# A change to a kernel

A Trainium2 kernel in raw Bass. Each change is traced through the code before it is run; then its result is given, and at the end why.

## The inputs

The reference program's inputs, by name, type and shape:

~~~text
L0_attn_x: float32 [1, 4096, 256]
L0_attn_Wq: float32 [256, 256]
L0_attn_bq: float32 [256]
L0_attn_Wk: float32 [256, 256]
L0_attn_bk: float32 [256]
L0_attn_Wv: float32 [256, 256]
L0_attn_bv: float32 [256]
L0_attn_Wo: float32 [256, 256]
L0_attn_bo: float32 [256]
L0_ffn_wqkv: float32 [2, 256, 1536]
L0_ffn_q_scale: float32 [2, 64]
L0_ffn_k_scale: float32 [2, 64]
L0_ffn_wo: float32 [2, 512, 256]
L0_ffn_ln_g: float32 [2, 256]
L0_ffn_ln_b: float32 [2, 256]
L0_ffn_w1: float32 [2, 256, 1364]
L0_ffn_b1: float32 [2, 1364]
L0_ffn_w2: float32 [2, 682, 256]
L0_ffn_b2: float32 [2, 256]
~~~

## The kernel

This version passes the check below. Parts that the changes do not touch are left out, as marked.

~~~python
import math
from contextlib import ExitStack, contextmanager
# ... lines 3 to 8 stand in the diff
ACT = mybir.ActivationFunctionType
AX = mybir.AxisListType
P = 128
S = 4096
E = 256
NT = S // P
C = 512
NC = S // C
TPC = C // P
EC = E // P
EPS = 1e-5
MASKED = -1e30
H, D = 16, 16
GH = 4
G = H // GH
DV = D + 1
NPART = 2
KQ = 3 * D
KM = KQ + NPART
ROWS = 64
VW = 32
VALL = (H - 1) * DV + VW
NPRE = 4
LH, LD = 8, 64
INNER = LH * LD
DEPTH = 2
HID = E * 4 * 2 // 3
HC = (HID + P - 1) // P
HP = HC * P
def repeat(eng, n, body):
    body(0)
    with eng.Fori(1, n) as c:
        body(c)
def upto(eng, s, n):
    if not isinstance(n, int) or n > 0:
        eng.wait_ge(s, n)
@contextmanager
def semaphores(nc, prefix=""):
    taken = []
    def sem(name):
        taken.append(nc.alloc_semaphore(prefix + name))
        return taken[-1]
# ... lines 51 to 57 left out
def project(nc, X, kst, qst, vall, consts, x, w_qkv, b_cols, b_v, cos, sin, ident, identb, mask_k, mask_q, k_parts, q_parts):
    with ExitStack() as ctx:
        def sb(name, shape, dt=F32):
            return ctx.enter_context(nc.sbuf_tensor(name, shape, dt))
        sem = ctx.enter_context(semaphores(nc, "p_"))
        id_sb, id_b, mk_sb, mq_sb = consts
# ... lines 64 to 81 left out
        parts = sb("pparts", [P, 2, 2 * NPART, C], F32R)
# ... lines 83 to 98 left out
        def _(sp):
# ... lines 100 to 105 left out
            def preload(c):
                for u in range(2):
                    sp.wait_ge(parts_out[u], 16 * 4 * (c + 1))
                load_k_block(sp, kst[0], k_parts, 0, c, pre_in)
                load_q_block(sp, qst[c], q_parts, 0, c, pre_in)
# ... lines 111 to 119 left out
            for dst, src in ((id_b, identb), (mk_sb, mask_k), (mq_sb, mask_q)):
# ... lines 121 to 124 left out
            for r in range(2):
                sp.dma_start(kst[0][ROWS * r + KQ:ROWS * r + KM, :, :].rearrange("a p (b n) -> a (p b) n", n=P).bitcast(F32),
# ... lines 127 to 151 left out
        def _(pool):
            def inverse(c):
                cols = slice(c * TPC, (c + 1) * TPC)
                pool.wait_ge(aggr_done, (c + 1) * TPC)
                pool.tensor_scalar(ve[:, cols], mv[:, cols, 1], EPS, None, ALU.add).then_inc(ve_done, 1)
# ... lines 157 to 163 left out
            pool.memset(kst[0][:, 0, :].bitcast(F32), 0.0).then_inc(kst_null, 1)
            inverse(0)
            pool.memset(kst[0][:, 1, :].bitcast(F32), 0.0).then_inc(kst_null, 1)
            inverse(1)
            for i in range(NPRE):
                pool.memset(qst[i][:, :, :].bitcast(F32), 0.0).then_inc(qst_null, 1)
            for c in range(NC):
                if c + 2 < NC:
                    inverse(c + 2)
                for u in range(2):
                    k = 2 * c + u
                    for s in range(2):
# ... lines 176 to 182 left out
                        pool.tensor_tensor(rot[:, u, s, :], t[:, u, 2 * s, :], t[:, u, 2 * s + 1, :],
                                           (ALU.subtract, ALU.add)[s]).then_inc(rot_done, 1)
                    for s in range(2 - u):
                        pool.wait_ge(rot_done, 2 * k + s + 1)
                        pool.wait_ge(hi_done, 2 * k + s + 1)
                        pool.tensor_tensor(parts[:, u, 2 + s, :], rot[:, u, s, :], parts[:, u, s, :].bitcast(F32), ALU.subtract
                                           ).then_inc(lo_pool, 1)
        @block.scalar
        def _(act):
# ... lines 192 to 234 left out
        def _(pe):
            def turn(c):
# ... lines 237 to 244 left out
            turn(0)
            pe.wait_ge(wh_done, 1)
            pe.wait_ge(wl_done, 1)
            for c in range(NC):
                b = c % 2
                for u in range(2):
# ... lines 251 to 260 left out
                    if u == 0 and c + 1 < NC:
                        turn(c + 1)
# ... lines 263 to 276 left out
        def _(dve):
# ... lines 278 to 292 left out
            def low(c):
                for e in range(EC):
                    dve.wait_ge(xh_done, c * EC + e + 1)
                    dve.tensor_tensor(xl[:, c % 2, e, :], ps_t[:, e, :], xh[:, c % 2, e, :].bitcast(F32), ALU.subtract
                                      ).then_inc(xl_done, 1)
            def rope(c, u):
                b = c % 2
                k = 2 * c + u
                for s in range(2):
                    dve.wait_ge(p_done, 2 * k + s + 1)
                    if u == 0 and s == 0:
                        dve.wait_ge(cs_in[b], 32 * (c // 2 + 1))
                    if c > 0:
                        dve.wait_ge(rot_done, 2 * (k - 2) + 2)
                    for i in range(2):
                        dve.scalar_tensor_tensor(out=t[:, u, s + 2 * i, :], in0=ps_p[u][:, s, :],
                                                 scalar=bc_sb[:, 2 * u + s:2 * u + s + 1], in1=cs[:, b, i ^ s, :],
                                                 op0=ALU.add, op1=ALU.mult).then_inc(rope_done, 1)
            def low_last(c):
                dve.wait_ge(rot_done, 4 * c + 4)
                dve.wait_ge(hi_done, 4 * c + 4)
                dve.tensor_tensor(parts[:, 1, 3, :], rot[:, 1, 1, :], parts[:, 1, 1, :].bitcast(F32), ALU.subtract
                                  ).then_inc(lo_dve, 1)
            measure(0)
            center(0)
            dve.wait_ge(wh_done, 1)
            dve.tensor_tensor(w_l[:, :, :], w_f[:, :, :], w_h[:, :, :].bitcast(F32), ALU.subtract).then_inc(wl_done, 1)
            measure(1)
            low(0)
            dve.wait_ge(bvh_done, 1)
            dve.tensor_tensor(bv_l[:, :], bv_sb[:, :], bv_h[:, :].bitcast(F32), ALU.subtract).then_inc(bvl_done, 1)
            dve.wait_ge(id_in, 32)
            dve.wait_ge(bvl_done, 1)
            dve.tensor_scalar(bv_l[:, :], bv_l[:, :], id_sb[:, 1:2], None, ALU.mult).then_inc(bvs_done, 1)
            dve.wait_ge(bvs_done, 1)
            dve.scalar_tensor_tensor(out=bv_m[:, :], in0=bv_h[:, :].bitcast(F32), scalar=id_sb[:, 0:1], in1=bv_l[:, :],
                                     op0=ALU.mult, op1=ALU.add).then_inc(bvm_done, 1)
            center(1)
            measure(2)
            for c in range(NC):
                rope(c, 0)
                if c > 0:
                    low_last(c - 1)
                if c + 1 < NC:
                    low(c + 1)
                if c + 2 < NC:
                    center(c + 2)
                rope(c, 1)
                if c + 3 < NC:
# ... lines 342 to 348 stand in the diff
    total = marks[-1]
    need = [0.0] * total
    for t in range(total):
        need[t] = float(max([marks[b] for b in range(len(order)) if starts[b] - AHEAD <= t]))
    for t in range(total - 2, -1, -1):
        need[t] = max(need[t], need[t + 1] - (1.25 if t < sum(sizes[:NC]) else 1.0))
# ... lines 355 to 374 stand in the diff
                turned += 1
            todo = []
        plan.append((b, todo))
    return first, plan
def load_k_block(eng, kst, k_parts, g, j, done):
    cols = slice(j * C, (j + 1) * C)
    kh = k_parts[g * GH:(g + 1) * GH, :, :, cols].rearrange("(p x) t d n -> x (t d) p n", x=2)
    for x in range(2):
        eng.dma_start(kst[ROWS * x:ROWS * x + 2 * D, :, cols].bitcast(F32), kh[x]).then_inc(done, 16)
        eng.dma_start(kst[ROWS * x + 2 * D:ROWS * x + KQ, :, cols].bitcast(F32), kh[x, 0:D]).then_inc(done, 16)
def load_q_block(eng, qst, q_parts, g, j, done):
    qh = q_parts[g * GH:(g + 1) * GH, :, :, j * C:(j + 1) * C].rearrange("(p x) t d n -> x (t d) p n", x=2)
    for x in range(2):
        eng.dma_start(qst[ROWS * x:ROWS * x + D, :, :].bitcast(F32), qh[x, 0:D]).then_inc(done, 16)
        eng.dma_start(qst[ROWS * x + D:ROWS * x + KQ, :, :].bitcast(F32), qh[x]).then_inc(done, 16)
def global_attention(nc, kst, qst, vall, consts, k_parts, q_parts, o_raw):
    with ExitStack() as ctx:
        def sb(name, shape, dt=F32):
            return ctx.enter_context(nc.sbuf_tensor(name, shape, dt))
        sem = ctx.enter_context(semaphores(nc))
        PAIRS = GH // 2
        QR, MR, SR, PR = 8, 2, 3, 3
        id_f, id_b, mk_sb, mq_sb = consts
        kst = kst + [sb("kst1", [P, PAIRS, S], F32R)]
        qst = qst + [sb(f"qst{i}", [P, PAIRS, C], F32R) for i in range(NPRE, QR)]
        one = sb("gone", [P, P])
        probs = sb("probs", [P, PR, GH, C])
# ... lines 402 to 409 stand in the diff
        ps_o = ctx.enter_context(nc.psum_tensor("ps_o", [P, C], F32))
        one_set, q_null, k_null, one_in = sem("g_one_set"), sem("g_q_null"), sem("g_k_null"), sem("g_one_in")
        zero_set = sem("g_zero_set")
        k_in = [[sem(f"g_k_in{h}_{j}") for j in range(NC)] for h in range(2)]
        q_in = [sem(f"g_q_in{i}") for i in range(QR)]
        m_in = [sem(f"g_m_in{i}") for i in range(QR)]
        max_scored = sem("g_max_scored")
        max_read = sem("g_max_read")
        negm_done = sem("g_negm_done")
        m1_done = sem("g_m1_done")
        split_done = sem("g_split_done")
        turned = sem("g_turned")
        mrow_done = sem("g_mrow_done")
        scored = sem("g_scored")
        exp_done = sem("g_exp_done")
        pv_done = sem("g_pv_done")
# ... lines 426 to 431 stand in the diff
        steps = [(b, g, j, i) for b, (g, j) in enumerate(order) for i in range(TPC * (j + 1))]
        NSTEP = len(steps)
        last_step = {st[0]: s for s, st in enumerate(steps)}
        stream = first + [u for _, todo in plan for u in todo]
# ... lines 436 to 441 stand in the diff
        def q_slot(b):
            return b % QR
        def q_use(b):
            return b // QR + 1
        def q_loads(b):
            return q_use(b) - (q_slot(b) < NPRE)
        def k_loads(g, j):
            return g // 2 + 1 - (g % 2 == 0 and j < NPRE)
        block = ctx.enter_context(nc.Block())
        def load_k(eng, g, j):
            load_k_block(eng, kst[g % 2], k_parts, g, j, k_in[g % 2][j])
        @block.sync
        def _(sp):
            def load_q(b):
                g, j = order[b]
                load_q_block(sp, qst[q_slot(b)], q_parts, g, j, q_in[q_slot(b)])
            for b in range(NPRE, QR):
                load_k(sp, 0, b)
                sp.wait_ge(q_null, b - NPRE + 1)
                load_q(b)
            sp.wait_ge(one_set, 1)
            sp.wait_ge(k_null, 1)
            for x in range(2):
                sp.dma_start(kst[1][ROWS * x + KQ:ROWS * x + KM, :, :].rearrange("a p (b n) -> a (p b) n", n=P).bitcast(F32),
                             one[:, :]).then_inc(one_in, 16)
            for j in range(NC):
                load_k(sp, 1, j)
            for _, kind, b in events:
                if kind == 0:
                    sp.wait_ge(mrow_done, b + 1)
# ... lines 472 to 478 stand in the diff
                    if b + QR < NB:
                        load_q(b + QR)
            for i in range(2):
                sp.wait_ge(o_out[i], 16 * (NB // 2))
        @block.gpsimd
        def _(pool):
            pool.memset(zero[:, :], 0.0).then_inc(zero_set, 1)
            for i in range(NPRE, QR):
# ... lines 487 to 503 stand in the diff
                act.wait_ge(pv_done, 2 * last_step[b] + 2)
                if b >= 2:
                    act.wait_ge(o_out[b % 2], 16 * (b // 2))
                act.activation(o_sb[:, b % 2, :], ps_o[:, :], ACT.Copy).then_inc(o_done, 1)
            queue = []
            for s, (b, g, j, i) in enumerate(steps):
                off = max(0, i - TPC * j) * P
                if s >= PR:
                    act.wait_ge(pv_done, 2 * (s - PR) + 2)
                for h in range(GH):
                    n = GH * s + h
                    act.wait_ge(scored, n + 1)
                    act.activation(probs[:, s % PR, h, off:C], sslots[n % SR][:, off:C], ACT.Exp, scale=float(D) ** -0.5
                                   ).then_inc(exp_done, 1)
                if i == 0 and b > 0:
                    take_sums(b - 1)
                    if b % NC == 0 and b // NC + 1 < G:
                        queue = [(b // NC + 1, jj) for jj in range(NC)]
                elif queue:
                    load_k(act, *queue.pop(0))
            take_sums(NB - 1)
        @block.vector
        def _(dve):
            dve.memset(ps_o[:, :], 0.0).then_inc(o_zero, 1)
            for unit in stream:
                b = unit[1]
                g, j = order[b]
                slot = mslots[place[unit] % MR]
                if unit[0] == "max":
                    _, _, a, hp, cc = unit
                    n = max_at[unit]
                    width = P * (a + 1) if cc == j else C
                    dve.wait_ge(max_scored, n + 1)
                    h = a * GH + 2 * hp
                    dve.tensor_reduce(mp[b % 2][:, h:h + 2, cc:cc + 1], slot[:, :, 0:width], AX.X, ALU.max).then_inc(max_read, 1)
                    if n + 1 == max_last[b]:
                        dve.wait_ge(max_read, n + 1)
                        if b >= 2:
                            dve.wait_ge(split_done, b - 1)
                        dve.tensor_reduce(negm[:, b % 2, :], mp[b % 2][:, :, 0:j + 1], AX.X, ALU.max, negate=True
                                          ).then_inc(negm_done, 1)
                else:
# ... lines 546 to 552 stand in the diff
            seen_k = set()
            seen_q = set()
            def need_k(g, j):
                for jj in range(j + 1):
                    if (g, jj) not in seen_k:
                        seen_k.add((g, jj))
                        if g == 1 and jj == 0:
                            pe.wait_ge(one_in, 32)
                        if k_loads(g, jj):
                            pe.wait_ge(k_in[g % 2][jj], 16 * 4 * k_loads(g, jj))
            def do(unit):
                b = unit[1]
                g, j = order[b]
                n = place[unit]
                slot = mslots[n % MR]
                if n >= MR:
                    old = stream[n - MR]
                    if old[0] == "max":
                        pe.wait_ge(max_read, max_at[old] + 1)
                    else:
                        pe.wait_ge(mrow_done, old[1] + 1)
                if unit[0] == "max":
                    _, _, a, hp, cc = unit
                    if b not in seen_q:
                        seen_q.add(b)
                        if q_loads(b):
                            pe.wait_ge(q_in[q_slot(b)], 16 * 4 * q_loads(b))
                    need_k(g, cc)
                    width = P * (a + 1) if cc == j else C
                    for x in range(2):
                        rows = slice(ROWS * x, ROWS * x + ROWS)
                        last = pe.matmul(slot[:, x, 0:width], qst[q_slot(b)][rows, hp, a * P:(a + 1) * P],
                                         kst[g % 2][rows, hp, cc * C:cc * C + width], start=True, stop=True)
                    if cc == j:
                        for x in range(2):
                            last = pe.matmul(slot[:, x, a * P:width], id_b[:, :], mq_sb[:, :], start=False, stop=True,
                                             skip_group_check=True)
# ... lines 590 to 621 stand in the diff
                if half == 0:
# ... lines 623 to 628 stand in the diff
                    last = pe.matmul(ps_o[32 * h:32 * h + VW, lo:hi], vall[:, i, (g * GH + h) * DV:(g * GH + h) * DV + VW],
                                     probs[:, s % PR, h, lo:hi], start=(i == 0 and half == 0), stop=(s == last_step[b]),
                                     tile_position=(0, 32 * h), skip_group_check=True)
                last.then_inc(pv_done, 1)
            for unit in first:
                do(unit)
            score(0, 0)
# ... lines 636 to 649 stand in the diff
        def sb(name, shape, dt=F32):
            return ctx.enter_context(nc.sbuf_tensor(name, shape, dt))
        sem = ctx.enter_context(semaphores(nc))
        HH = H // 2
        wo_sb = sb("owo", [P, 2, E])
        bo_sb = sb("obo", [P, E])
        id_sb = sb("oid", [P, P])
        sel = sb("osel", [P, P, D])
        den = sb("oden", [P, C])
        rec = sb("orec", [P, C])
        raw = sb("oraw", [P, 2, S])
        on = sb("oon", [P, 2, 2, C])
        Y = sb("oy", [P, NT, E])
        ps_d = [ctx.enter_context(nc.psum_tensor(f"ops_d{i}", [P, C], F32)) for i in range(4)]
        ps_y = [ctx.enter_context(nc.psum_tensor(f"ops_y{i}", [P, 2, E], F32)) for i in range(4)]
        id_in, const_in, den_in = sem("o_id_in"), sem("o_const_in"), sem("o_den_in")
        raw_in = [sem(f"o_raw_in{c}") for c in range(NC)]
        sel_done = sem("o_sel_done")
        rec_done = sem("o_rec_done")
        bc_done = sem("o_bc_done")
        on_done = sem("o_on_done")
        y_done = sem("o_y_done")
        y_out = sem("o_y_out")
        y_stored = sem("o_y_stored")
        block = ctx.enter_context(nc.Block())
        @block.sync
        def _(sp):
            sp.dma_start(id_sb[:, :], ident).then_inc(id_in, 16)
            for c in range(NC):
                sp.dma_start(den[H * c:H * c + H, :], o_raw[:, c, D::32, :]).then_inc(den_in, 16)
            sp.dma_start(wo_sb[:, :, :], w_o).then_inc(const_in, 16)
            sp.dma_start(bo_sb[:, :], b_o).then_inc(const_in, 16)
            for c in range(NC):
                for g in range(G):
                    at = (g % 2) * GH * D
                    sp.dma_start(raw[at:at + GH * D, g // 2, c * C:(c + 1) * C],
                                 o_raw[g, c, :, :].rearrange("(h d) n -> h d n", d=32)[:, 0:D, :]).then_inc(raw_in[c], 16)
            for c in range(NC):
                sp.wait_ge(y_out, 2 * c + 2)
                sp.dma_start(y_rows[:, c * TPC:(c + 1) * TPC, :], Y[:, c * TPC:(c + 1) * TPC, :]).then_inc(y_stored, 16)
            sp.wait_ge(y_stored, 16 * NC)
        @block.scalar
        def _(act):
# ... lines 693 to 696 left out
        def _(pe):
# ... lines 698 to 723 left out
        def _(dve):
# ... lines 725 to 727 left out
            def weigh(c):
                dve.wait_ge(raw_in[c], 16 * G)
                for e in range(2):
                    n = 2 * c + e
                    dve.wait_ge(bc_done, n + 1)
                    if c >= 2:
                        dve.wait_ge(y_done, 2 * (c - 1))
                    dve.tensor_tensor(on[:, c % 2, e, :], raw[:, e, c * C:(c + 1) * C], ps_d[n % 4][:, :], ALU.mult).then_inc(on_done, 1)
            weigh(0)
            for c in range(NC):
                if c + 1 < NC:
                    weigh(c + 1)
                for b in range(2):
                    n = 2 * c + b
                    dve.wait_ge(y_done, n + 1)
                    dve.tensor_tensor(Y[:, TPC * c + 2 * b:TPC * c + 2 * b + 2, :], ps_y[n % 4][:, :, :],
                                      bo_sb[:, :].rearrange("p (o e) -> p o e", o=1).broadcast_to([P, 2, E]), ALU.add).then_inc(y_out, 1)
def local_attention_layer(nc, layer, X, w_qkv, w_o, rope, scale_cols, ident, identb, window_mask):
    with ExitStack() as ctx:
        def sb(name, shape, dt=F32):
            return ctx.enter_context(nc.sbuf_tensor(f"a{layer}_{name}", shape, dt))
        sem = ctx.enter_context(semaphores(nc, f"a{layer}_"))
        def psum(name, shape):
            return ctx.enter_context(nc.psum_tensor(f"a{layer}_{name}", shape, F32))
# ... lines 752 to 754 left out
        RW, PR, VR = 6, 4, 10
# ... lines 756 to 780 left out
        negm = sb("negm", [P, 2, RW * P], F32R)
        PT = sb("PT", [P, PR, 4, 2 * N2])
# ... lines 783 to 794 left out
        (xt_done, hh_done, hl_done, p_done, sq_done, rope_done, rot_done, ss_done, sse_done, sst_done, ssc_done, rn_done, rnx_done,
         bc_done, nrm_done, v_done, vc_done, s1_done, max_done, mh_done, ml_done, mt_done, nm_done, s2_done, exp_done,
# ... lines 797 to 812 left out
        def _(sp):
# ... lines 814 to 824 left out
        def _(pool):
# ... lines 826 to 829 left out
            def low_part(p, q):
                if live(p):
# ... lines 832 to 834 left out
                    pool.tensor_tensor(oT_lo[:, 2 * q:2 * q + 2, :].rearrange("p a b -> p (a b)"),
                                       on[:, 2 * q:2 * q + 2, :].rearrange("p a b -> p (a b)"),
                                       oT_hi[:, 2 * q:2 * q + 2, :].rearrange("p a b -> p (a b)").bitcast(F32), ALU.subtract
                                       ).then_inc(olo_done, 1)
            for k in range(NI + 4):
                low_part(k - 4, 1)
                if live(k):
                    for g in range(4):
# ... lines 843 to 846 left out
                        pool.tensor_tensor(rot[:, g, :, :].rearrange("p a b -> p (a b)"),
                                           t[:, n % 2, 0, :, :].rearrange("p a b -> p (a b)"),
                                           t[:, n % 2, 1, :, :].rearrange("p a b -> p (a b)"), ALU.add).then_inc(rot_done, 1)
# ... lines 850 to 856 left out
        def _(act):
# ... lines 858 to 863 left out
            def weights(kb):
                for b in range(2):
                    act.wait_ge(s2_done, kb + 1)
                    if b == 0 and kb >= PR:
                        act.wait_ge(av_done, 2 * (last_pair(kb - PR) + 1))
                    w = N2 if kb + 1 < NT else P
                    act.activation(PT[:, kb % PR, 2 * b:2 * b + 2, :].rearrange("p i (q c) -> p i q c", q=2)[:, :, :, 0:w],
                                   SU[:, 2 * b:2 * b + 2, :].rearrange("p i (q c) -> p i q c", q=2)[:, :, :, 0:w],
                                   ACT.Exp).then_inc(exp_done, 1)
            def turn_max(w):
# ... lines 874 to 876 left out
                act.activation(negm[:, :, (w % RW) * P:(w % RW + 1) * P], B7[:, 0:N2].rearrange("p (q c) -> p q c", q=2), ACT.Copy
# ... lines 878 to 937 left out
        def _(pe):
# ... lines 939 to 942 left out
            def mask_unit():
                for i in range(4):
                    pe.matmul(SU[:, i, :], idb_sb[:, :], mask[:, :], start=True, stop=False, skip_group_check=True)
            def score_max(w):
                if w >= 1:
                    pe.wait_ge(max_done, 2 * w)
                if w >= 3:
                    pe.wait_ge(exp_done, 2 * (w - 2))
                mask_unit()
                a = (w % RW) * P
                for q in range(2):
                    pe.wait_ge(nrm_done, 2 * (w // 2) + q + 1)
                    for d in range(2):
                        for at, off, n in (spans(w - 1, 2) if w else [(0, P, P)]):
                            for i in range(4):
                                rows = slice(32 * i, 32 * i + 32)
                                last = pe.matmul(SU[:, i, q * N2 + off:q * N2 + off + n], QK[rows, 4 * q + d, a:a + P],
                                                 QK[rows, 4 * q + 2 + d, at:at + n], start=False, stop=(d == 1),
                                                 tile_position=(32 * i, 0), skip_group_check=True)
                last.then_inc(s1_done, 1)
            def score_turned(kb):
                pe.wait_ge(max_done, 2 * min(kb + 3, NT))
                if kb >= 1:
                    pe.wait_ge(exp_done, 2 * kb)
# ... lines 967 to 970 left out
                for q in range(2):
                    for at, off, n in runs:
                        for i in range(4):
                            rows = slice(32 * i, 32 * i + 32)
                            pe.matmul(SU[:, i, q * N2 + off:q * N2 + off + n], row1[rows, :], negm[rows, q, at:at + n],
                                      start=False, stop=False, tile_position=(32 * i, 0), skip_group_check=True)
                for q in range(2):
                    for d in range(2):
                        for at, off, n in runs:
                            for i in range(4):
                                rows = slice(32 * i, 32 * i + 32)
                                last = pe.matmul(SU[:, i, q * N2 + off:q * N2 + off + n], QK[rows, 4 * q + 2 + d, a:a + P],
                                                 QK[rows, 4 * q + d, at:at + n], start=False, stop=(d == 1),
                                                 tile_position=(32 * i, 0), skip_group_check=True)
# ... lines 985 to 1013 left out
            def values(n):
# ... lines 1015 to 1019 left out
                else:
# ... lines 1021 to 1024 left out
                    elif k >= 1:
# ... lines 1026 to 1031 left out
            def weigh(p, q):
                k = p + 3
                pe.wait_ge(rope_done, 4 * (4 * min(k, NI - 1) + 2 + q + 1))
                if k >= NI:
                    pe.wait_ge(nrm_done, 2 * NI)
                if p >= 1:
                    pe.wait_ge(on_done, 2 * (p - 1) + q + 1)
                if q == 0:
                    pe.wait_ge(exp_done, 2 * (2 * p + 2))
                    pe.wait_ge(vc_done, 2 * p + 2)
                    pe.wait_ge(nm_done, min(2 * k - 1, NT))
                else:
                    pe.wait_ge(ssc_done, min(k + 1, NI))
                    if p >= 1:
                        pe.wait_ge(x2_done, p)
                sums = (B7, B6)[q]
                parts = [(kb, pc, oc, n) for kb, pc, oc, n in ((2 * p - 1, P, 0, P), (2 * p, 0, 0, N2), (2 * p + 1, 0, P, P))
                         if kb >= 0]
                for d in range(3):
                    for j, (kb, pc, oc, n) in enumerate(parts):
                        for i in range(4):
                            h = 4 * q + i
                            out = BP[q][32 * i:32 * i + 32, d, oc:oc + n] if d < 2 else sums[32 * i:32 * i + 32, oc:oc + n]
                            v = V[:, kb % VR, h * LD + HQ * d:h * LD + HQ * d + HQ] if d < 2 else ones[:, :]
                            last = pe.matmul(out, v, PT[:, kb % PR, i, q * N2 + pc:q * N2 + pc + n],
                                             start=(d != 1 and j == 0), stop=(j == len(parts) - 1),
                                             tile_position=(0, 32 * i), skip_group_check=True)
                last.then_inc(av_done, 1)
            for k in range(NI + 4):
# ... lines 1061 to 1072 left out
                if live(k - 4):
                    weigh(k - 4, 1)
# ... lines 1075 to 1115 left out
                if live(k):
                    pe.wait_ge(sq_done, 4 * k + 4)
                    pe.wait_ge(vc_done, 2 * k + 2)
                    for d in range(2):
                        for g in range(4):
                            last = pe.matmul(B6[32 * g:32 * g + 32, 0:N2], blocks[:, :], sq[:, g, d, :], start=(d == 0),
                                             stop=(d == 1), tile_position=(0, 32 * g), skip_group_check=True)
# ... lines 1123 to 1130 left out
                if live(k - 3):
                    weigh(k - 3, 0)
        @block.vector
        def _(dve):
# ... lines 1135 to 1141 left out
            dve.tensor_tensor(wq_lo[:, :, :].rearrange("p a b -> p (a b)"), stage[:, 0:EC * 3 * INNER],
                              wq_hi[:, :, :].rearrange("p a b -> p (a b)").bitcast(F32), ALU.subtract).then_inc(wl_done, 1)
# ... lines 1144 to 1146 left out
            dve.tensor_tensor(wo_lo[:, :, :].rearrange("p a b -> p (a b)"), stage[:, 0:OC * E],
                              wo_hi[:, :, :].rearrange("p a b -> p (a b)").bitcast(F32), ALU.subtract).then_inc(wl_done, 1)
            dve.wait_ge(nsc_done, 1)
            dve.wait_ge(set_done, 10)
            def row_max(w):
# ... lines 1152 to 1166 left out
                dve.scalar_tensor_tensor(out=lo, in0=mx[:, w % 2, :, :], scalar=-1.0, in1=hi.bitcast(F32),
                                         op0=ALU.mult, op1=ALU.subtract).then_inc(ml_done, 1)
            def turn(k, g):
# ... lines 1170 to 1194 left out
            for k in range(NI + 4):
                if win(2 * k - 3):
                    row_max(2 * k - 3)
                if live(k):
# ... lines 1199 to 1206 left out
                    dve.tensor_tensor(hT_lo[:, k % 2, :, 1:N2 + 1], B7[:, :].rearrange("p (e n) -> p e n", e=EC),
                                      hT_hi[:, k % 2, :, 1:N2 + 1].bitcast(F32), ALU.subtract).then_inc(hl_done, 1)
# ... lines 1209 to 1221 left out
                if live(k - 4):
# ... lines 1223 to 1225 left out
                    dve.tensor_tensor(xt, B6[:, :], xt, ALU.add).then_inc(x2_done, 1)
                if live(k):
                    turn(k, 0)
                    turn(k, 1)
                if win(2 * k - 2):
                    row_max(2 * k - 2)
                if live(k):
                    turn(k, 2)
                    turn(k, 3)
# ... lines 1235 to 1240 left out
def mlp_layer(nc, layer, X, w_1, w_2, b_1, ln_cols, b_2, ident, shift, carry):
    with ExitStack() as ctx:
        def sb(name, shape, dt=F32):
            return ctx.enter_context(nc.sbuf_tensor(f"m{layer}_{name}", shape, dt))
        sem = ctx.enter_context(semaphores(nc, f"m{layer}_"))
        def psum(name, shape):
            return ctx.enter_context(nc.psum_tensor(f"m{layer}_{name}", shape, F32))
# ... lines 1248 to 1279 left out
        def slots(eng, slot):
            slot(0)
            with eng.Fori(1, NC) as k:
                slot(k)
            slot(NC)
# ... lines 1285 to 1290 left out
        def _(sp):
# ... lines 1292 to 1298 left out
        def _(pool):
            pool.memset(half[:, :], -0.5).then_inc(half_set, 1)
            pool.wait_ge(half_set, 1)
            def slot(k):
# ... lines 1303 to 1306 left out
                if live(k - 1):
                    c = k - 1
                    for m in range(HC):
# ... lines 1310 to 1312 left out
                        pool.tensor_tensor(u_lo[:, m, :], uf[:, m % 2, :], u_hi[:, m, :].bitcast(F32), ALU.subtract
                                           ).then_inc(ul_done, 1)
            slots(pool, slot)
        @block.scalar
        def _(act):
# ... lines 1318 to 1322 left out
            def slot(k):
# ... lines 1324 to 1339 left out
            slots(act, slot)
        @block.tensor
        def _(pe):
# ... lines 1343 to 1345 left out
            def slot(k):
                if live(k):
                    upto(pe, hn_done, 2 * TPC * k)
                    for a in range(TPC):
                        first = isinstance(k, int) and k == 0 and a == 0
                        last = pe.matmul(bank_sh[:, a, :], sh_sb[:, :], tile(k, a)[:, :, P:E], start=True, stop=first)
                        if not first:
# ... lines 1353 to 1355 left out
                if live(c):
                    pe.wait_ge(hlo_done, c * EC + EC)
                    pe.wait_ge(hhi_done, c * EC + EC)
                    for m in range(HC):
                        for side in range(2):
# ... lines 1361 to 1364 left out
                            elif n == 0:
# ... lines 1366 to 1390 left out
            slots(pe, slot)
        @block.vector
        def _(dve):
            for i, (hi, lo, s, n) in enumerate(((w1_hi, w1_lo, w1_in, EC * 2 * HP), (w2_hi, w2_lo, w2_in, HC * E))):
                dve.wait_ge(wh_done, i + 1)
                dve.tensor_tensor(lo[:, :, :].rearrange("p a b -> p (a b)"), stage[:, 0:n],
                                  hi[:, :, :].rearrange("p a b -> p (a b)").bitcast(F32), ALU.subtract).then_inc(wl_done, 1)
            dve.wait_ge(const_in, 6 * 16)
            def slot(k):
                c = k - 1
                if live(k):
# ... lines 1402 to 1411 left out
                    dve.tensor_scalar(ve[:, :], mv[:, :, 1], EPS, None, ALU.add).then_inc(ve_done, 1)
                    dve.wait_ge(rs_done, k + 1)
                    upto(dve, th_done, k * EC)
                    for a in range(TPC):
                        dve.tensor_scalar(hn[:, a, 0:P], tile(k, a)[:, :, 0:P].rearrange("p a e -> p (a e)"), mv[:, a, 0:1],
                                          rstd[:, a:a + 1], ALU.subtract, ALU.mult).then_inc(hn_done, 1)
                        dve.tensor_scalar(hn[:, a, P:E], bank_sh[:, a, :], mv[:, a, 0:1],
                                          rstd[:, a:a + 1], ALU.subtract, ALU.mult).then_inc(hn_done, 1)
                if live(c):
                    upto(dve, x3_done, c * TPC)
                    for a in range(TPC):
                        dve.tensor_tensor(xb[:, a, :], tile(c, a).rearrange("p a e -> p (a e)"), b2_sb[:, :], ALU.add
                                          ).then_inc(xb_done, 1)
                    for m in range(HC):
# ... lines 1426 to 1432 left out
                        dve.scalar_tensor_tensor(out=uf[:, m % 2, :], in0=bank_u[(2 * m + 1) % UR][:, :],
                                                 scalar=b1_sb[:, m:m + 1], in1=gl[:, m % 2, :], op0=ALU.add, op1=ALU.mult
# ... lines 1435 to 1439 left out
                if live(k):
# ... lines 1441 to 1445 left out
                    for e in range(EC):
                        dve.wait_ge(hhi_done, k * EC + e + 1)
                        dve.tensor_tensor(h_lo[:, e, :], hf[:, e, :], h_hi[:, e, :].bitcast(F32), ALU.subtract
                                          ).then_inc(hlo_done, 1)
                if live(c):
# ... lines 1451 to 1453 left out
                    for a in range(TPC):
                        dve.tensor_tensor(tile(c, a).rearrange("p a e -> p (a e)"), bank_y[:, a, :], xb[:, a, :], ALU.add
                                          ).then_inc(x3_done, 1)
            slots(dve, slot)
def gate(nc, X, y_rows, x, out):
    with ExitStack() as ctx:
# ... lines 1460 to 1463 left out
        sem = ctx.enter_context(semaphores(nc))
# ... lines 1465 to 1470 left out
        def rows(d, c):
            return d[c * C:(c + 1) * C, :].rearrange("(a p) e -> p a e", p=P)
        @block.sync
        def _(sp):
            for c in range(NC):
                sp.dma_start(part(Y, c), part(y_rows, c)).then_inc(y_in[c], 16)
                sp.dma_start(part(x0, c), rows(x, c)).then_inc(x_in[c], 16)
            for c in range(NC):
                sp.wait_ge(sum_done, c + 1)
                sp.dma_start(rows(out, c), part(pr, c)).then_inc(stored, 16)
            sp.wait_ge(stored, 16 * NC)
        @block.scalar
        def _(act):
# ... lines 1484 to 1486 left out
        def _(dve):
            for c in range(NC):
# ... lines 1489 to 1493 left out
                dve.tensor_tensor(part(pr, c), part(sg, c), part(x0, c), ALU.add).then_inc(sum_done, 1)
def build(nc, t, out, stop=99):
    X = nc.alloc_sbuf_tensor("X", [P, NT, E], F32)
    y_rows = nc.dram_tensor("y_rows", [P, NT, E], F32).ap()
    k_parts = nc.dram_tensor("k_parts", [H, NPART, D, S], F32).ap()
    q_parts = nc.dram_tensor("q_parts", [H, NPART, D, S], F32).ap()
    o_raw = nc.dram_tensor("o_raw", [G, NC, P, C], F32).ap()
    with ExitStack() as ctx:
        def sb(name, shape, dt=F32):
            return ctx.enter_context(nc.sbuf_tensor(name, shape, dt))
        kst = [sb("kst0", [P, GH // 2, S], F32R)]
        qst = [sb(f"qst{i}", [P, GH // 2, C], F32R) for i in range(NPRE)]
        vall = sb("vall", [P, NT, VALL])
        consts = (sb("id_f", [P, P]), sb("id_b", [P, P], BF16), sb("mk_sb", [P, P], BF16), sb("mq_sb", [P, P], BF16))
        project(nc, X, kst, qst, vall, consts, t["x"], t["w_qkv"], t["b_cols"], t["b_v"], t["cos"], t["sin"], t["ident"],
                *(t[n].bitcast(BF16) for n in ("identb", "mask_k", "mask_q")), k_parts, q_parts)
        global_attention(nc, kst, qst, vall, consts, k_parts, q_parts, o_raw)
# ... lines 1511 to 1518 left out
def lay_out(inp):
# ... lines 1520 to 1524 left out
    def rows(w):
# ... lines 1526 to 1530 left out
    arr["w_qkv"] = rows(np.concatenate([wq[halves].T, wk[halves].T, wv.T], axis=1))
# ... lines 1532 to 1542 left out
    arr["w_o"] = rows(f["L0_attn_Wo"].T)
    arr["b_o"] = np.ascontiguousarray(np.broadcast_to(f["L0_attn_bo"], (P, E)))
    for l in range(DEPTH):
# ... lines 1546 to 1548 left out
        arr["w_lqkv" + n] = rows(np.concatenate([wqkv[:, by_half], wqkv[:, INNER + by_half], wqkv[:, 2 * INNER:]], axis=1)
                                 ).reshape(P, -1)
        arr["w_lo" + n] = rows(f["L0_ffn_wo"][l][by_half]).reshape(P, -1)
# ... lines 1552 to 1556 left out
        arr["w_1" + n] = rows(w1p.reshape(E, 2 * HP)).reshape(P, -1)
# ... lines 1558 to 1560 left out
        arr["w_2" + n] = rows(w2p).reshape(P, -1)
# ... lines 1562 to 1567 left out
    base = (hd.astype(np.float64) + 0.4 * LD) / (1.4 * LD)
    grow = base[None, :] ** ((np.arange(S)[:, None] - S // 2) / (P / 2.0))
# ... lines 1570 to 1577 left out
def kernel(**inputs):
# ... lines 1579 to 1582 left out
    t = {n: nc.dram_tensor("in_" + n, a.shape, mybir.dt.from_np(a.dtype), kind="ExternalInput").ap()
         for n, a in arrays.items()}
    out = nc.dram_tensor("out", (S, E), F32, kind="ExternalOutput").ap()
# ... lines 1586 to 1588 left out
~~~

## The check

Each version is built for the chip and then run in the instruction-level simulator with its race detector on. The run must end, and the outputs must be finite and agree with the reference within bounds. A version can fail by a data race, a semaphore race, a deadlock, NaN or inf, wrong values, a read of memory that it has not written, or a refusal by the build. The simulator fills memory that was never written with NaN and refuses most reads of bytes that still belong to an earlier tile.

## Change 1, to the kernel above

~~~diff
--- before.py
+++ after.py
@@ -3,6 +3,7 @@
 import concourse.bass as bass
 from concourse import mybir
 F32 = mybir.dt.float32
+I32 = mybir.dt.int32
 BF16 = mybir.dt.bfloat16
 F32R = mybir.dt.float32r
 ALU = mybir.AluOpType
@@ -342,7 +343,7 @@
                     measure(c + 3)
             low_last(NC - 1)
 def pace(order):
-    AHEAD = 6
+    AHEAD = 9
     sizes = [TPC * (j + 1) * (GH // 2) for g, j in order]
     marks = [sum(sizes[:b + 1]) for b in range(len(order))]
     starts = [m - n for m, n in zip(marks, sizes)]
@@ -355,20 +356,26 @@
     units = []
     for b, (g, j) in enumerate(order):
         units += [("max", b, a, hp, cc) for a in range(TPC) for hp in range(GH // 2) for cc in range(j + 1)]
+    LATE = 3
     sent, turned = 0, 0
+    full_at = {}
     first, plan = [], []
     for t in range(total):
         b = [x for x in range(len(order)) if starts[x] <= t][-1]
         todo = []
         if t:
-            while turned < len(order) and marks[turned] <= sent:
+            while turned < len(order) and marks[turned] <= sent and t >= full_at[turned] + LATE:
                 todo.append(("turn", turned))
                 turned += 1
         want = math.ceil(need[t])
         todo += units[sent:want]
         sent = max(sent, want)
+        for x in range(len(order)):
+            if x not in full_at and marks[x] <= sent:
+                full_at[x] = t
         if t == 0:
-            first = todo[:marks[0]] + [("turn", 0)] + todo[marks[0]:]
+            ahead = min(marks[0] + LATE, len(todo))
+            first = todo[:ahead] + [("turn", 0)] + todo[ahead:]
             turned = 1
             while turned < len(order) and marks[turned] <= sent:
                 first.append(("turn", turned))
@@ -402,8 +409,9 @@
         mp = [sb(f"mp{i}", [P, TPC * GH, NC]) for i in range(2)]
         negm = sb("negm", [P, 2, TPC * GH])
         zero = sb("mzero", [P, TPC * GH])
-        msplit = sb("msplit", [P, 2, TPC * GH, NPART], F32R)
-        mrow = sb("mrow", [GH * NPART, 2, C], F32R)
+        MROWS = GH * NPART * TPC
+        msplit = sb("msplit", [P, 2, GH, NPART, TPC], F32R)
+        mrow = sb("mrow", [MROWS, 2, P], F32R)
         o_sb = sb("o_sb", [P, 2, C])
         mslots = [ctx.enter_context(nc.psum_tensor(f"ps_m{i}", [P, 2, C], F32)) for i in range(MR)]
         sslots = [ctx.enter_context(nc.psum_tensor(f"ps_s{i}", [P, C], F32)) for i in range(SR)]
@@ -426,6 +434,7 @@
         o_done = sem("g_o_done")
         o_out = [sem(f"g_o_out{i}") for i in range(2)]
         o_zero = sem("g_o_zero")
+        trimmed = sem("g_trimmed")
         order = [(g, j) for g in range(G) for j in (range(NC) if g % 2 == 0 else reversed(range(NC)))]
         NB = len(order)
         first, plan = pace(order)
@@ -436,6 +445,11 @@
         place = {u: n for n, u in enumerate(stream)}
         max_at = {u: n for n, u in enumerate([u for u in stream if u[0] == "max"])}
         max_last = {u[1]: n + 1 for u, n in max_at.items()}
+        full_at = {u[1]: -1 for u in first if u[0] == "max"}
+        full_at.update({u[1]: t for t, (_, todo) in enumerate(plan) for u in todo if u[0] == "max"})
+        diagonal_steps = [s for s, (b, g, j, i) in enumerate(steps) if i >= TPC * j]
+        trim_at = {s: n for n, s in enumerate(diagonal_steps)}
+        pool_order = sorted([(full_at[b] + 1, 0, b) for b in range(NB)] + [(2 * s + 1, 1, s) for s in diagonal_steps])
         turn_time = {u[1]: -1 for u in first if u[0] == "turn"}
         turn_time.update({u[1]: t for t, (_, todo) in enumerate(plan) for u in todo if u[0] == "turn"})
         events = sorted([(turn_time[b], 0, b) for b in range(NB)] + [(2 * last_step[b] + 2, 1, b) for b in range(NB)])
@@ -472,7 +486,7 @@
                     for h in range(GH):
                         row = ROWS * (h % 2) + KQ
                         sp.dma_start(qst[q_slot(b)][row:row + NPART, h // 2, :].bitcast(F32),
-                                     mrow[NPART * h:NPART * h + NPART, b % 2, :].bitcast(F32)).then_inc(m_in[q_slot(b)], 16)
+                                     mrow[NPART * TPC * h:NPART * TPC * (h + 1), b % 2, :].bitcast(F32)).then_inc(m_in[q_slot(b)], 16)
                 else:
                     sp.wait_ge(o_done, b + 1)
                     sp.dma_start(o_raw[order[b][0], order[b][1], :, :], o_sb[:, b % 2, :]).then_inc(o_out[b % 2], 16)
@@ -487,17 +501,28 @@
                 pool.memset(qst[i][:, :, :].bitcast(F32), 0.0).then_inc(q_null, 1)
             pool.memset(one[:, :], 1.0).then_inc(one_set, 1)
             pool.wait_ge(zero_set, 1)
-            for b in range(NB):
-                p = b % 2
-                if b == 2:
-                    pool.memset(kst[1][:, :, :].bitcast(F32), 0.0).then_inc(k_null, 1)
-                pool.wait_ge(negm_done, b + 1)
-                if b >= 2:
-                    pool.wait_ge(turned, b - 1)
-                pool.tensor_tensor(msplit[:, p, :, 0], negm[:, p, :], zero[:, :], ALU.add).then_inc(m1_done, 1)
-                pool.wait_ge(m1_done, b + 1)
-                pool.tensor_tensor(msplit[:, p, :, 1], negm[:, p, :], msplit[:, p, :, 0].bitcast(F32), ALU.subtract
-                                   ).then_inc(split_done, 1)
+            for _, kind, n in pool_order:
+                if kind == 0:
+                    b, p = n, n % 2
+                    if b == 2:
+                        pool.memset(kst[1][:, :, :].bitcast(F32), 0.0).then_inc(k_null, 1)
+                    pool.wait_ge(negm_done, b + 1)
+                    if b >= 2:
+                        pool.wait_ge(turned, b - 1)
+                    by_head = negm[:, p, :].rearrange("q (a h) -> q h a", h=GH)
+                    pool.tensor_tensor(msplit[:, p, :, 0, :], by_head, zero[:, :].rearrange("q (h a) -> q h a", h=GH), ALU.add
+                                       ).then_inc(m1_done, 1)
+                    pool.wait_ge(m1_done, b + 1)
+                    pool.tensor_tensor(msplit[:, p, :, 1, :], by_head, msplit[:, p, :, 0, :].bitcast(F32), ALU.subtract
+                                       ).then_inc(split_done, 1)
+                else:
+                    _, _, j, i = steps[n]
+                    off = (i - TPC * j) * P
+                    for hp in range(PAIRS):
+                        pool.wait_ge(exp_done, GH * n + 2 * hp + 2)
+                        corner = probs[:, n % PR, 2 * hp:2 * hp + 2, off:off + P]
+                        pool.affine_select(corner, corner, pattern=[[0, 2], [1, P]], compare_op=ALU.is_ge, fill=0.0, base=0,
+                                           channel_multiplier=-1).then_inc(trimmed, 1)
         @block.scalar
         def _(act):
             def take_sums(b):
@@ -546,7 +571,7 @@
                     dve.wait_ge(turned, b + 1)
                     if b >= 2:
                         dve.wait_ge(m_in[q_slot(b - 2)], 16 * GH * q_use(b - 2))
-                    dve.tensor_copy(mrow[:, b % 2, :], slot[0:GH * NPART, 0, :]).then_inc(mrow_done, 1)
+                    dve.tensor_copy(mrow[:, b % 2, :], slot[0:MROWS, 0, 0:P]).then_inc(mrow_done, 1)
         @block.tensor
         def _(pe):
             pe.wait_ge(o_zero, 1)
@@ -590,32 +615,21 @@
                     last.then_inc(max_scored, 1)
                 else:
                     pe.wait_ge(split_done, b + 1)
-                    for a in range(TPC):
-                        last = pe.matmul(slot[0:GH * NPART, 0, a * P:(a + 1) * P],
-                                         msplit[:, b % 2, a * GH:(a + 1) * GH, :].rearrange("p h t -> p (h t)").bitcast(F32),
-                                         id_f[:, :], start=True, stop=True)
-                    last.then_inc(turned, 1)
+                    pe.matmul(slot[0:MROWS, 0, 0:P], msplit[:, b % 2, :, :, :].rearrange("p h t a -> p (h t a)").bitcast(F32),
+                              id_f[:, :], start=True, stop=True).then_inc(turned, 1)
             def score(s, hp):
                 b, g, j, i = steps[s]
                 off = max(0, i - TPC * j) * P
                 if i == 0 and hp == 0:
                     pe.wait_ge(m_in[q_slot(b)], 16 * GH * q_use(b))
                     need_k(g, j)
-                diagonal = i >= TPC * j
                 for x in range(2):
                     n = GH * s + 2 * hp + x
                     if n >= SR:
                         pe.wait_ge(exp_done, n - SR + 1)
                     rows = slice(ROWS * x, ROWS * x + ROWS)
-                    last = pe.matmul(sslots[n % SR][:, off:C], kst[g % 2][rows, hp, i * P:(i + 1) * P],
-                                     qst[q_slot(b)][rows, hp, off:C], start=True, stop=True)
-                    if not diagonal:
-                        last.then_inc(scored, 1)
-                if diagonal:
-                    for x in range(2):
-                        n = GH * s + 2 * hp + x
-                        pe.matmul(sslots[n % SR][:, off:off + P], id_b[:, :], mk_sb[:, :], start=False, stop=True,
-                                  skip_group_check=True).then_inc(scored, 1)
+                    pe.matmul(sslots[n % SR][:, off:C], kst[g % 2][rows, hp, i * P:(i + 1) * P],
+                              qst[q_slot(b)][rows, hp, off:C], start=True, stop=True).then_inc(scored, 1)
             def weigh(s, half):
                 b, g, j, i = steps[s]
                 off = max(0, i - TPC * j) * P
@@ -623,6 +637,8 @@
                     if i == 0 and b > 0:
                         pe.wait_ge(o_done, b)
                     pe.wait_ge(exp_done, GH * s + GH)
+                    if s in trim_at:
+                        pe.wait_ge(trimmed, PAIRS * (trim_at[s] + 1))
                 mid = (off + C) // 2
                 lo, hi = ((off, mid), (mid, C))[half]
                 for h in range(GH):
@@ -636,14 +652,13 @@
             score(0, 1)
             for t, (_, todo) in enumerate(plan):
                 s, hp = t // 2, t % 2
-                if hp:
-                    weigh(s, 0)
-                elif s >= 1:
-                    weigh(s - 1, 1)
+                if s >= 1:
+                    weigh(s - 1, hp)
                 if s + 1 < NSTEP:
                     score(s + 1, hp)
                 for unit in todo:
                     do(unit)
+            weigh(NSTEP - 1, 0)
             weigh(NSTEP - 1, 1)
 def project_out(nc, y_rows, o_raw, w_o, b_o, ident):
     with ExitStack() as ctx:
~~~

### Trace

1. The diff, hunk by hunk.
 - `I32` is added; no printed line uses it.
 - `pace`: `AHEAD` goes from 6 to 9, `LATE = 3` and `full_at` delay each ("turn", b), and turn 0 sits 3 units later in `first`.
 - `msplit` becomes [P,2,4,2,4] and `mrow` [32,2,128].
 - New semaphore `trimmed`; new tables `full_at`, `trim_at`, `pool_order`.
 - SP: the `mrow` source slice has 8 rows per head.
 - Pool: one loop over `pool_order` mixes splits (kind 0) with `affine_select` on `probs` (kind 1). The `kst[1]` memset with `k_null` stays under `b == 2`.
 - DVE: `mrow` copy takes `slot[0:MROWS, 0, 0:P]`.
 - PE: the turn is one matmul, the mask matmul is gone from `score`, `weigh` waits on `trimmed`, and both weigh halves are one half-step later.

2. New layout of the maxima. DVE writes `negm` at `h = a * GH + 2 * hp`, so its order is (a h). The view "q (a h) -> q h a" gives [128,4,4], matching `msplit[:, p, :, 0, :]` and the `zero` view. The flattened (h t a) stationary has 32 columns, so the output is 32 partitions by 128 columns in one bank. For head h, rows 8h to 8h+7 run over t then a; the destination is 2 rows of 512, over t then a*128+n. Both streams name 1024 elements in one order. Whether the builder accepts [2,512] against [8,128] is not printed; differing shapes already appear in the `one` DMA, [2,64,128] against [128,128]. No verdict rests on this.

3. Is the trim right? The value is col − partition, kept when ≥ 0. `probs` has keys on partitions and queries on columns, and `off` starts the tile's diagonal corner, so query ≥ key is kept. The operand is SBUF, so GpSimd may touch it. Pool waits `exp_done` ≥ 4n+2hp+2, which covers heads 2hp and 2hp+1. PE's `pe.wait_ge(trimmed, PAIRS * (trim_at[s] + 1))` orders the weigh after both selects. ACT rewrites the slot only after `pv_done` ≥ 2(s−3)+2, which follows that weigh. Closed.

4. Does the shifted weigh lock PE against ACT? At t=2s PE runs weigh(s−1,0), then score(s+1,0), which needs `exp_done` up to 4s+3. At t=2s+1 it runs weigh(s−1,1), then score(s+1,1), which needs up to 4s+5, the first exp of step s+1. ACT reaches that exp after `take_sums`, if any, whose `pv_done` comes from the weigh just issued. No cycle here.

5. Pool's order at the start. Work out `need[0]`. Sizes in group 0 are 8, 16, 24, 32, 40, 48, 56, 64; starts 0, 8, 24, 48, 80, 120, 168, 224; marks 8, 24, 48, 80, 120, 168, 224, 288. With `AHEAD` 9, block 1 is due at t ≤ 0, giving 24. Block 2 is due at 15: 48 − 15·1.25 = 29.25. Block 3 at 39: 80 − 48.75 = 31.25. Block 4 at 71: 120 − 88.75 = 31.25. Block 5 at 111: 29.25; block 6 at 159: 25.25; block 7 at 215: 19.25. Block 8 at 279 gives 352 − 348.75 = 3.25. In later groups the lead is at most 64 + 9 = 73, with slope 1 back to t=288, so they ask at most 361 there and 361 − 360 = 1 at t=0. So `want` at t=0 is 32, and `first` holds blocks 0 and 1 whole and only 8 of block 2's 24 max units.

6. Therefore in the kernel `full_at` is −1 for blocks 0 and 1. Block 2 needs 48 units sent; block 3's line gives need 80 − 1.25·26 = 47.5 at t=13, so `full_at[2]` is about 13, and at any rate at least 1. `pool_order` then begins (0,0,0), (0,0,1), then (1,1,0), the trim of step 0, since step 0 is (b 0, g 0, j 0, i 0) with i ≥ 0. The entry for split 2 has key about 14, and more trims precede it.

7. What does that move? `if b == 2: pool.memset(kst[1]...).then_inc(k_null, 1)` used to follow split 1 with no wait on exps between. Now Pool reaches it only after trim 0. Trim 0 waits `pool.wait_ge(exp_done, 2)`.

8. Who raises `exp_done` to 2? ACT, after `scored` ≥ 1 and 2, which come from score(0,0) on PE. That call, with i == 0 and hp == 0, first runs `pe.wait_ge(m_in[q_slot(b)], 16 * GH * q_use(b))`: `m_in[0]` ≥ 64.

9. Who raises `m_in[0]`? To 64, only SP's kind 0 event for b=0, inside `for _, kind, b in events:`. Before that loop SP's own stream has `sp.wait_ge(one_set, 1)` and then `sp.wait_ge(k_null, 1)`, unchanged by the diff. `one_set` is satisfied, as Pool's memset of `one` precedes the mixed loop. `k_null` is raised only at split 2.

10. Could another line open it? Every printed increment of `k_null` in this function is the b == 2 one; `project` has its own `kst_null`. Could the PE skip ahead to block 2's units? Those lie in `plan`, after `score(0, 0)` in PE's stream, and Pool's position is fixed by its own order anyway. The cycle is closed: Pool at trim 0 waits for ACT, ACT for PE, PE for SP, SP for Pool. Each engine runs its own instruction stream and joins the others only through semaphores, as the Trainium skill's architecture page states, so no schedule escapes.

11. Does anything fail before it? Splits 0 and 1 wait `negm_done` 1 and 2; the max units in `first` need `q_in`/`k_in` only where loads exist, all issued before SP's stop. Turns 0 and 1 read `msplit` after `split_done`, and both `mrow` copies need no `m_in`. So execution reaches score(0,0) cleanly, then stops.

12. Weighing: the layout, trim and weigh shift hold up on the printed lines. The moved `kst[1]` memset forms a four-engine cycle at the very first step, certain on every schedule. The remaining doubt is a build refusal over the reshaped DMA or the select, which would come earlier. The forecast is a deadlock.

Verdict before the run: it deadlocks (chance of passing: 3 in 100).

### Result

The version deadlocked.

~~~text
DeadlockException: Deadlock detected!
simulate(): machine quiescent with 62 timeline(s) still parked — deadlock:
  core 0 I-10649: parked on SemWait { wait: SyncWait { sync_type: semaphore, id: 129, ant_name: Some("g_m_in0"), wait_mode: sem_ge_imm, wait_value: Some(64), wait_reg: None }, receive_overhead_ns: 29 }
  core 0 I-1637: parked on SemWait { wait: SyncWait { sync_type: semaphore, id: 102, ant_name: Some("g_k_null"), wait_mode: sem_ge_imm, wait_value: Some(1), wait_reg: None }, receive_overhead_ns: 0 }
  core 0 I-2011: parked on SemWait { wait: SyncWait { sync_type: semaphore, id: 145, ant_name: Some("g_exp_done"), wait_mode: sem_ge_imm, wait_value: Some(2), wait_reg: None }, receive_overhead_ns: 35 }
~~~

## Trying a fix

Step 10 names this cycle: PE is parked on g_m_in0 at 64, SP on g_k_null at 1, and Pool's trim 0 on g_exp_done at 2. The kst[1] memset must precede every trim; split 1 has key 0 and trim 0 has key 1.

~~~diff
--- before.py
+++ after.py
@@ -505,5 +505,5 @@
                 if kind == 0:
                     b, p = n, n % 2
-                    if b == 2:
+                    if b == 1:
                         pool.memset(kst[1][:, :, :].bitcast(F32), 0.0).then_inc(k_null, 1)
                     pool.wait_ge(negm_done, b + 1)
~~~

Pool now raises k_null after split 0 and before split 1, with no wait on any exp, so SP can reach the mrow event that feeds g_m_in0. Later splits sort after the trims their PE units depend on, and turns of block b-2 come well before block b is full. No space or count changes. What remains is a hidden fault in the trim or new row layout, which never ran to the end; both recount cleanly. Chance of passing: 86 in 100.

The patched version passed the check.

The pass confirms that the ring is gone and that splits, trims, turns and weighs complete in this order; the patched version was not run on a chip. It is a cure that keeps the whole change, but split 1 now queues behind the memset. "must precede every trim" is too strong: SP's `k_null` wait and the loads behind it could instead move into the `events` loop, behind block 0's kind 0 event.

## Why change 1 failed

The rule: a wait must not stand, in its engine's own order, ahead of work that the increment it waits for depends on. It comes from the code; the Trainium skill's architecture page adds that each engine has its own instruction stream and synchronizes only through semaphores. Before the change Pool's loop held no wait on an exp, so the memset after split 1 was always reached. A chip would hang too (not run).

The trace in hindsight. The forecast was right, and by the real cause; steps 6 to 9 decided it.

Recounted: `need[0]` is 31.25, so 32 units are sent, 8 of them block 2's; at t=13 the need is 47.5, so `full_at[2]` is 13. The score waits of 4s+3 and 4s+5 also hold. Three side remarks are false, and none touches the ring. Step 2 says that DVE writes `negm` at `h = a * GH + 2 * hp`; that index is the one into `mp`, and `negm`, reduced from `mp` in one piece, keeps its (a h) order. Step 10 puts block 2's units in `plan`, but 8 of its 24 max units are in `first`, before `score(0, 0)`; only the other 16 and its turn lie in `plan`. Step 1 says that `LATE` delays each turn, but block 1's turn is appended to `first` without that test.

The doubts left in steps 2 and 12, a build refusal over the reshaped DMA or the select, are settled: the failing version built and ran, and the patched version keeps those lines and passed.

To carry over. When a change puts waits into an engine's loop, list the increments that come later in that engine's order and follow each to its waiter. Check whether that waiter, in its own program order, stands ahead of what the new wait needs, directly or through other engines.
